# A change to a kernel

A Trainium2 kernel in raw Bass. Each change is traced through the code before it is run; then its result is given, and at the end why.

## The inputs

From the reference program:

~~~python
kernel_name = 'mk_decoder_postln_d1_seqx_r4_3fc7e9'
~~~

The reference program's inputs, by name, type and shape:

~~~text
x: float32 [2, 1024, 256]
ctx_1024: float32 [2, 77, 256]
mask_BxS2_bf1: bool [2, 77]
L0_attn_w_qkv: float32 [256, 768]
L0_attn_w_out: float32 [256, 256]
L0_attn_bandha_gate: float32 [16, 8]
L0_xattn_Wq: float32 [256, 256]
L0_xattn_bq: float32 [256]
L0_xattn_Wk: float32 [256, 256]
L0_xattn_bk: float32 [256]
L0_xattn_Wv: float32 [256, 256]
L0_xattn_bv: float32 [256]
L0_xattn_Wo: float32 [256, 256]
L0_xattn_bo: float32 [256]
L0_ffn_router_w: float32 [256, 16]
L0_ffn_expert_bias: float32 [16]
L0_ffn_shared_w1: float32 [1, 256, 1024]
L0_ffn_shared_w2: float32 [1, 256, 1024]
L0_ffn_shared_w3: float32 [1, 1024, 256]
L0_ffn_routed_w1: float32 [16, 256, 256]
L0_ffn_routed_w2: float32 [16, 256, 256]
L0_ffn_routed_w3: float32 [16, 256, 256]
~~~

## The kernel

This version passes the check below. Parts that the changes do not touch are left out, as marked.

~~~python
from contextlib import ExitStack
import numpy as np
import concourse.bass as bass
from concourse import mybir
ALU = mybir.AluOpType
ACT = mybir.ActivationFunctionType
AX = mybir.AxisListType
F32 = mybir.dt.float32
BF16 = mybir.dt.bfloat16
I32 = mybir.dt.int32
U32 = mybir.dt.uint32
U16 = mybir.dt.uint16
U8 = mybir.dt.uint8
P = 128
B, S, D = 2, 1024, 256
TOK = B * S
HD = 16
SKV = 77
KD = D // P
CH = 512
NCH = TOK // CH
CPB = S // CH
GH = 4
NG = D // HD // GH
NN = B * NG
QT = S // P
TPC = CH // P
NT = TOK // P
FH = 1024
NE, RH, TOPK = 16, 256, 2
# ... lines 31 to 34 left out
LOWEST = -3e38
LATER_KEY = -1e30
RING = 3
ITEMS = 3
QUERY_PARTS = (0, 0, 0, 1, 1, 2)
KEY_PARTS = (0, 1, 2, 0, 1, 0)
STACK = len(QUERY_PARTS) * HD
SMALL = 16 * 13
TALA_CYCLES = (5, 6, 7, 8)
def row_groups(parts):
    runs, r = [], 0
    while r < len(parts):
        n = 1
        step = 0 if r + 1 < len(parts) and parts[r + 1] == parts[r] else 1
        while r + n < len(parts) and parts[r + n] == parts[r] + step * n:
            n += 1
        runs.append((r, r + n, parts[r], 1 if step == 0 else n, n if step == 0 else 1))
        r += n
    return runs
def bf16_bits(x):
    bits = int(np.float32(x).view(np.uint32))
    return (bits + 0x7FFF + ((bits >> 16) & 1)) >> 16
# ... lines 57 to 66 left out
class Attention:
    def __init__(self, causal):
        self.causal = causal
        self.keys = P if causal else SKV
        if causal:
            self.units = []
            for i in range(QT):
                for kc in range(i // TPC + 1):
                    w = min(CH, (i + 1) * P - CH * kc)
                    per = CH // w
                    self.units += [(i, kc, h0, per, w) for h0 in range(0, GH, per)]
            order = ((0, 3, 1, 2), (0, 7, 1, 6, 5, 4, 2, 3))
            self.steps = [(c, j, max(0, j - TPC * c) * P) for c in range(CPB) for j in order[c]]
            self.unit_steps, self.top_step = 8, 9
# ... lines 81 to 89 stand in the diff
        self.last = [max(s for s, e in enumerate(self.steps) if e[0] == c) for c in range(CPB)]
        self.diagonal = [s for s, (c, j, _) in enumerate(self.steps) if causal and j >= TPC * c]
        self.top_row = STACK + self.extra
        self.max_rows, self.exp_rows = STACK + self.extra, STACK + self.extra + 3
# ... lines 94 to 98 left out
    def output_at(self, s, lag):
        return [(back, c) for back in (1, 0) for c in range(CPB) if self.last[c] + lag == s + self.ns * back]
FINISH = {(NCH - 2, 4 + part): (0, part) for part in range(TOPK + 2)}
FINISH.update({(NCH - 1, 4 * n + part): (1 + n, part) for n in range(2) for part in range(TOPK + 2)})
# ... lines 103 to 109 stand in the diff
    xk_parts_d = nc.dram_tensor("xk_parts_d", [3, NN, GH * HD, SKV], BF16, kind="Internal").ap()
    o_self_d = nc.dram_tensor("o_self_d", [NN, P, S], F32, kind="Internal").ap()
    o_cross_d = nc.dram_tensor("o_cross_d", [NN, P, S], F32, kind="Internal").ap()
    slots_x_d = nc.dram_tensor("slots_x_d", [(TILES + 1) * P, D], F32, kind="Internal").ap()
    slots_y_d = nc.dram_tensor("slots_y_d", [TILES * P, D], F32, kind="Internal").ap()
    ctx = ExitStack()
    with ctx:
        def sb(name, shape, dt=F32):
            return ctx.enter_context(nc.sbuf_tensor(name, shape, dt))
        def sem(name):
            return ctx.enter_context(nc.semaphore(name))
        def sems(name, n):
            return [sem(f"{name}{i}") for i in range(n)]
        PS = ctx.enter_context(nc.psum_tensor("PS", [P, 8, CH], F32))
# ... lines 124 to 126 left out
        region_r = sb("region_r", [P, 24576])
        region_s = sb("region_s", [P, 6144])
        region_m = sb("region_m", [P, 6144])
        region_w = sb("region_w", [P, 2560])
        used = {}
        def carve(region, key, shape, dt=F32, parts=P):
            words = int(np.prod(shape)) * (2 if dt == BF16 else 4) // 4
            at = used.get(key, 0)
            used[key] = at + words
            assert at + words <= region.shape[1], (key, at + words)
            flat = region[0:parts, at:at + words]
            if dt != F32:
                flat = flat.bitcast(dt)
            names = "abcde"[:len(shape)]
            if len(shape) == 1:
                return flat
            return flat.rearrange(f"p ({' '.join(names)}) -> p {' '.join(names)}",
                                  **{n: s for n, s in zip(names[1:], shape[1:])})
        rows_flat = rows[:].rearrange("p t d -> p (t d)")
        wqkv_s = carve(rows_flat, "rows", [KD, 3 * D])
        gate_rows = carve(rows_flat, "rows", [2, D])
        phase_s = carve(rows_flat, "rows", [S])
# ... lines 149 to 161 stand in the diff
        o_rec = carve(region_s, "s", [CPB, CH // 32])
        xk_all = carve(region_s, "s", [NN, GH * SKV], BF16)
        xv_all = carve(region_s, "s", [NN, GH * HD])
        fill_row = carve(region_s, "s", [3, B * SKV], BF16, parts=1)
        v_all = feat_b[:].rearrange("p k t -> p (k t)").rearrange("p (n t r) -> p n t r", n=NN, t=QT)
        whole = carve(region_m, "m", [ITEMS, CH])
        rest = carve(region_m, "m", [ITEMS, CH])
# ... lines 169 to 175 stand in the diff
        wv_s = carve(region_w, "w", [KD, D])
        wxo_s = carve(region_w, "w", [KD, D])
        w12_s = region_r[:, 0:NE * KD * 2 * RH].rearrange("p (e k n) -> p e k n", e=NE, k=KD)
# ... lines 179 to 203 left out
        idf = sb("idf", [P, P])
# ... lines 205 to 208 left out
        tops = sb("tops", [P, GH, QT, 2])
        ntop = sb("ntop", [P, P])
# ... lines 211 to 226 left out
        gate_in, wqkv_in, small_in, ident_in, cross_w_in, rows_in = map(sem, (
            "gate_in", "wqkv_in", "small_in", "ident_in", "cross_w_in", "rows_in"))
        xT_in, oT_in, oxT_in = sems("xT_in", NCH), sems("oT_in", NCH), sems("oxT_in", NCH)
        xk_stored, xk_in, ones_rows, zeroed = map(sem, ("xk_stored", "xk_in", "ones_rows", "zeroed"))
# ... lines 231 to 245 stand in the diff
                self.tops_ready = sem(f"{a}_tops_ready")
                self.top_split = sem(f"{a}_top_split")
# ... lines 248 to 254 stand in the diff
                self.o_scaled = sem(f"{a}_o_scaled")
                self.o_ready = sem(f"{a}_o_ready")
                self.o_stored = sems(f"{a}_o_stored", CPB)
        class BlockSignals:
            def __init__(self, a):
                self.out_ready = sem(f"{a}_out_ready")
                self.added = sem(f"{a}_added")
                self.stat_step = sem(f"{a}_stat_step")
                self.var_ready = sem(f"{a}_var_ready")
                self.std_ready = sem(f"{a}_std_ready")
                self.rstd_ready = sem(f"{a}_rstd_ready")
# ... lines 266 to 281 stand in the diff
        slot_stored = sems("slot_stored", 2)
        final_step, out_stored = sem("final_step"), sem("out_stored")
# ... lines 284 to 289 stand in the diff
            sync.dma_start(gate_rows[:, 1, :], gate_pick).then_inc(gate_in, 16)
            sync.dma_start(phase_s, phase).then_inc(gate_in, 16)
            sync.dma_start(wqkv_s, w_qkv.rearrange("(k p) n -> p k n", p=P)).then_inc(wqkv_in, 16)
            xT_v = xT.rearrange("(k p) t -> p k t", p=P)
            for n in range(NCH):
                sync.dma_start(feat_a[:, :, n * CH:(n + 1) * CH], xT_v[:, :, n * CH:(n + 1) * CH]).then_inc(xT_in[n], 16)
            for dst, src in ((idf[:], ident_f), (idb[:].bitcast(U16), ident_b), (causal_s[:].bitcast(U16), causal), (before_s[:], before)):
                sync.dma_start(dst, src).then_inc(ident_in, 16)
            def store_parts(it, n, m, dst_d, tile):
# ... lines 299 to 301 left out
                dst = dst_d[:, g0:g0 + 2, :, c * CH:(c + 1) * CH].rearrange("s g r t -> (g r) s t")
                sync.dma_start(dst, parts[:, it % ITEMS, :, :]).then_inc(parts_stored[it % ITEMS], 16)
# ... lines 304 to 312 stand in the diff
                            src = src.to_broadcast([copies, HD, GH * S])
                        dst = st[r0 * HD:r1 * HD, p, :, :].rearrange("r h t -> r (h t)")
                        sync.dma_start(dst, src).then_inc(s.stacks_in[p], 16)
            def store_output(A, s, dst_d, n, c):
                sync.wait_ge(s.o_ready, CPB * (n + 1) + (c + 1))
                sync.sem_inc(sync_turn, 1)
                dst = dst_d[bass.ds(n, 1), :, c * CH:(c + 1) * CH].rearrange("o r t -> (o r) t")
                sync.dma_start(dst, o_nrm[:, c, :]).then_inc(s.o_stored[c], 16)
            def store_top_rows(A, s, n, p):
# ... lines 322 to 328 stand in the diff
                    g0 = NG * b + 2 * k
                    src = src_d[g0:g0 + 2, :, c * CH:(c + 1) * CH].rearrange("g (h r) t -> (g h) r t", r=32)[:, 0:HD, :]
# ... lines 331 to 351 stand in the diff
                    load_output(in_sems, dst_d, c)
                pair(NN - 2, (NN - 2) % RING, False)
                pair(NN - 1, (NN - 1) % RING, True)
                for c in range(CPB):
                    sync.wait_ge(s.o_stored[c], 16 * (NN + 1))
                    load_output(in_sems, dst_d, CPB + c)
            for n in range(NCH):
                for m in range(4):
                    store_parts(4 * n + m, n, m, (q_parts_d, k_parts_d)[m // KD], m % KD)
# ... lines 361 to 371 stand in the diff
                    g0 = NG * b + 2 * m
                    src = xk_parts[:, :, (B * m + b) * SKV:(B * m + b + 1) * SKV]
                    sync.dma_start(xk_parts_d[:, g0:g0 + 2, :, :].rearrange("s g r t -> (g r) s t"), src).then_inc(xk_stored, 16)
            sync.wait_ge(xk_stored, 16 * KD * B)
            sync.wait_ge(ones_rows, 2)
            for r, part in enumerate(KEY_PARTS):
                src = xk_parts_d[part].rearrange("n (d h) t -> d n (h t)", d=HD)
                sync.dma_start(xk_all[r * HD:(r + 1) * HD, :, :], src).then_inc(xk_in, 16)
            for r in range(3):
                for b in range(B):
                    src = fill_row[:, r, b * SKV:(b + 1) * SKV][:, None, :].to_broadcast([1, NG * GH, SKV])
                    dst = xk_all[STACK + r:STACK + r + 1, NG * b:NG * (b + 1), :].rearrange("o g (h t) -> o (g h) t", h=GH)
                    sync.dma_start(dst, src).then_inc(xk_in, 16)
# ... lines 385 to 396 stand in the diff
            sync.wait_ge(bias_added, NT // TPC)
            for dst, src in ((sw1_s, sw1), (sw2_s, sw2)):
                sync.dma_start(dst, src.rearrange("(k p) n -> p k n", p=P)).then_inc(shared_w_in, 16)
            sync.dma_start(sw3_s, sw3.rearrange("(k p) n -> p k n", p=P)).then_inc(shared_w_in, 16)
            for q in range(4):
                e0, e1 = NE // 4 * q, NE // 4 * (q + 1)
                for w, src in enumerate((rw1, rw2)):
                    dst = w12_s[:, e0:e1, :, w * RH:(w + 1) * RH].rearrange("p e k n -> p (e k) n")
                    sync.dma_start(dst, src[e0:e1].rearrange("e (k p) n -> p (e k) n", p=P)).then_inc(routed_w_in[q], 16)
                dst = w3_s[:, e0:e1, :, :].rearrange("p e k n -> p (e k) n")
                sync.dma_start(dst, rw3[e0:e1].rearrange("e (k p) n -> p (e k) n", p=P)).then_inc(routed_w_in[q], 16)
            def load_slot(j, p):
                src = slots_x_d[bass.ds(j * P, P), :]
# ... lines 410 to 438 left out
        def _(pool):
# ... lines 440 to 446 left out
            def part3(it):
                r = it % ITEMS
                pool.wait_ge(part2_ready, it + 1)
                pool.tensor_tensor(parts[:, r, 2, :], rest[:, r, :], parts[:, r, 1, :], ALU.subtract).then_inc(part3_ready, 1)
            for it in range(N_ITEMS):
                part3(it)
            def stage(A, s, n, p):
                if A.causal:
                    src = v_all[:, bass.ds(n, 1), :, :].rearrange("p o t (h d) -> p (o t) h d", d=HD)
                    pool.tensor_copy(v_st[:, p, :, :, 0:HD], src).then_inc(s.staged, 1)
# ... lines 457 to 464 stand in the diff
                rec = o_rec[:, c, :, None].to_broadcast([P, CH // 32, HD])
                pool.tensor_tensor(blocks, blocks, rec, ALU.mult).then_inc(s.o_scaled, 1)
            def self_attention(A, s):
                def pair(n, p):
                    for st, (_, _, q0) in enumerate(A.steps):
                        if st in A.diagonal:
                            pool.wait_ge(s.exp_done, 2 * (A.ns * n + st + 1))
                            pool.sem_inc(pool_turn, 1)
                            blk = probs[:, st % A.slots, :, q0:q0 + P]
                            pool.affine_select(out=blk, in_=blk, pattern=[[0, GH], [1, P]], compare_op=ALU.is_ge,
                                               fill=zero, base=0, channel_multiplier=-1).then_inc(s.masked, 1)
# ... lines 476 to 528 left out
        def _(act):
# ... lines 530 to 559 left out
            for n in range(NCH):
# ... lines 561 to 566 left out
                for v in range(2):
                    act.wait_ge(v_ready, 2 * n + v + 1)
                    for u in range(2):
                        ins = act.activation(v_all[:, NG * b:NG * (b + 1), TPC * c + 2 * v + u, :],
                                             PS[:, 4 + v, u * D:(u + 1) * D].rearrange("p (g r) -> p g r", g=NG), ACT.Copy)
                    ins.then_inc(v_taken, 1)
# ... lines 573 to 579 stand in the diff
                        for hp in range(2):
                            act.wait_ge(s.scores_ready, 2 * (A.ns * n + st) + hp + 1)
                            act.activation(probs[0:A.keys, st % A.slots, 2 * hp:2 * hp + 2, q0:CH],
                                           PS[0:A.keys, 2 + 2 * hp:4 + 2 * hp, q0:CH], ACT.Exp, scale=SCALE).then_inc(s.exp_done, 1)
                with act.Fori(0, LOOPS) as i:
                    for p in range(RING):
                        exponentials(RING * i + p)
                exponentials(NN - 2)
                exponentials(NN - 1)
# ... lines 589 to 591 left out
                act.activation(std[:], mean_var[:, :, 1], ACT.Sqrt, bias=eps_s[:]).then_inc(g.std_ready, 1)
            def take_turned(g, n):
# ... lines 594 to 600 stand in the diff
                if n:
                    take_turned(n1, n - 1)
                    it = N_ITEMS + KD * (n - 1)
                    part1(it)
# ... lines 605 to 611 stand in the diff
                if n:
                    take_turned(n2, n - 1)
            act.wait_ge(logits_ready, 1)
            act.activation(scores, PS[:, 7, 0:NT * NE].rearrange("p (t e) -> p t e", e=NE), ACT.Sigmoid).then_inc(scores_done, 1)
            def shared_chunk(n):
                for h in range(FH // P):
                    act.wait_ge(hid_ready, 2 * (FH // P) * n + 2 * h + 1)
                    act.wait_ge(hid_done, (FH // P) * n + max(0, h - 1))
                    act.activation(sil[:, h % 2, :], PS[:, 2 * (h % 2), :], ACT.Silu).then_inc(sil_done, 1)
                    chunk, part = FINISH.get((n, h), (0, 0))
# ... lines 622 to 647 left out
        def _(pe):
# ... lines 649 to 653 left out
            for m in range(KD):
                for k in range(KD):
                    mm = pe.matmul(PS[:, 6, m * B * SKV:(m + 1) * B * SKV], wk_s[:, k, m * P:(m + 1) * P], ctxT_s[:, k, :],
                                   start=(k == 0), stop=(k == KD - 1))
            mm.then_inc(ctx_ready, 1)
            for b in range(B):
                for k in range(KD):
                    mm = pe.matmul(PS[0:SKV, 7, b * D:(b + 1) * D], ctxT_s[:, k, b * SKV:(b + 1) * SKV], wv_s[:, k, :],
# ... lines 662 to 665 left out
            for n in range(NCH):
                pe.wait_ge(xT_in[n], 16)
                for m in range(4):
                    if n:
                        pe.wait_ge(whole_ready, 4 * (n - 1) + m + 1)
                    for k in range(KD):
                        mm = pe.matmul(PS[:, m, :], wqkv_s[:, k, m * P:(m + 1) * P], feat_a[:, k, n * CH:(n + 1) * CH],
                                       start=(k == 0), stop=(k == KD - 1))
                    mm.then_inc(projected, 1)
                if n:
                    pe.wait_ge(v_taken, 2 * n)
                for v in range(2):
                    for u in range(2):
                        t0 = n * CH + (2 * v + u) * P
                        for k in range(KD):
# ... lines 681 to 704 stand in the diff
                def turn_tops(n):
                    pe.wait_ge(s.tops_ready, n + 1)
                    pe.transpose(PS[:, A.nu % 2, 0:P], ntop[:], idf[:]).then_inc(s.unit_ready, 1)
                def scores(n, p, st, hp):
                    c, j, q0 = A.steps[st]
# ... lines 710 to 719 stand in the diff
                    if hp == 0:
                        pe.wait_ge(s.exp_done, 2 * (A.ns * n + st + 1))
# ... lines 722 to 741 stand in the diff
                                max_unit(n + 1, p1, k)
                    for st in range(A.ns):
# ... lines 744 to 746 left out
                        for hp in range(2):
                            if st >= A.lag:
                                values(n, p, st - A.lag, hp)
                            elif not first:
                                values(n - 1, q % RING, A.ns + st - A.lag, hp)
                            units(st, 2 + hp)
# ... lines 753 to 762 stand in the diff
                        pair(RING * i + (q + 1), i, q)
                pair(NN - 1, LOOPS, 0)
# ... lines 765 to 767 left out
            def out_projection(g, n, w, in_sems):
                pe.wait_ge(in_sems[n], 16 * KD)
                for t in range(TPC * n, TPC * (n + 1)):
                    if t >= TPC:
                        pe.wait_ge(g.added, t - TPC + 1)
                    for k in range(KD):
                        mm = pe.matmul(PS[:, t % TPC, 0:D], feat_a[:, k, t * P:(t + 1) * P], w[:, k, :],
                                       start=(k == 0), stop=(k == KD - 1))
                    mm.then_inc(g.out_ready, 1)
            def turn(g, n):
                for k in range(KD):
                    if n:
                        pe.wait_ge(g.turned_taken, KD * (n - 1) + k + 1)
                    for u in range(TPC):
                        t = TPC * n + u
                        pe.wait_ge(g.normed, t + 1)
                        mm = pe.transpose(PS[:, 4 + k, u * P:(u + 1) * P], rows[:, t, k * P:(k + 1) * P], idf[:])
                    mm.then_inc(g.turned, 1)
            pe.wait_ge(whole_ready, N_ITEMS)
            pe.wait_ge(v_taken, 2 * NCH)
# ... lines 788 to 794 stand in the diff
                    out_projection(n1, n, wo_s, oT_in)
                if n:
                    turn(n1, n - 1)
                    pe.wait_ge(n1.turned_taken, KD * n)
                    for m in range(KD):
                        if n > 1:
                            pe.wait_ge(whole_ready, N_ITEMS + KD * (n - 2) + m + 1)
                        for k in range(KD):
                            mm = pe.matmul(PS[:, 6 + m, :], wq_s[:, k, m * P:(m + 1) * P], feat_b[:, k, (n - 1) * CH:n * CH],
                                           start=(k == 0), stop=(k == KD - 1))
                        mm.then_inc(projected, 1)
# ... lines 806 to 813 stand in the diff
                    out_projection(n2, n, wxo_s, oxT_in)
                if n:
                    turn(n2, n - 1)
                    pe.wait_ge(n2.turned_taken, KD * n)
                    for t in range(TPC * (n - 1), TPC * n):
                        for k in range(KD):
                            mm = pe.matmul(PS[:, 7, t * NE:(t + 1) * NE], feat_b[:, k, t * P:(t + 1) * P], router_s[:, k, :],
                                           start=(k == 0), stop=(k == KD - 1))
            mm.then_inc(logits_ready, 1)
# ... lines 823 to 830 left out
            def shared_chunk(n):
                hs = FH // P
                for h in range(hs + 1):
                    if h < hs:
                        pe.wait_ge(hid_done, hs * n + max(0, h - 1))
                        for w, ws in enumerate((sw1_s, sw2_s)):
                            for k in range(KD):
                                mm = pe.matmul(PS[:, 2 * (h % 2) + w, :], ws[:, k, h * P:(h + 1) * P],
# ... lines 839 to 920 left out
        def _(v):
# ... lines 922 to 985 left out
            def attention(A, s):
                ring_units = A.nu + 1
                def take_unit(n, k):
                    i, kc, h0, nh, w = A.units[k]
                    v.wait_ge(s.unit_ready, ring_units * n + k + 1)
                    v.tensor_reduce(tops[:, h0:h0 + nh, i, kc], PS[:, k % 2, 0:nh * w].rearrange("p (a w) -> p a w", a=nh),
                                    AX.X, ALU.max).then_inc(s.unit_taken, 1)
                def fold_tops(n):
                    v.wait_ge(s.unit_taken, ring_units * n + A.nu)
                    v.wait_ge(s.unit_ready, ring_units * n)
                    v.tensor_reduce(ntop[:, 0:GH * QT], tops[:].rearrange("p h i c -> p (h i) c"), AX.X, ALU.max,
                                    negate=True).then_inc(s.tops_ready, 1)
                def split_tops(n):
# ... lines 999 to 1011 stand in the diff
                    v.transpose(o_blk[:, c, :], PS[:, 6 + c, :]).then_inc(s.o_taken, 1)
                    v.wait_ge(s.o_taken, CPB * (n + 1) + c + 1)
                    v.reciprocal(o_rec[:, c, :], o_blk[:, c, HD:CH:32]).then_inc(s.rec_ready, 1)
                def give_output(n, c):
                    v.wait_ge(s.o_scaled, CPB * n + c + 1)
                    v.wait_ge(s.o_stored[c], 16 * (n + 1))
                    v.transpose(o_nrm[:, c, :], o_blk[:, c, :]).then_inc(s.o_ready, 1)
                def pair(n):
                    first, last = (isinstance(n, int) and n == e for e in (0, NN - 1))
                    for st in range(A.ns):
# ... lines 1022 to 1031 left out
                            if not (first and back):
                                give_output(n - back, c)
                        if st == A.top_step and not last:
# ... lines 1035 to 1044 stand in the diff
                        pair(RING * i + (q + 1))
                pair(NN - 1)
                if not A.causal:
# ... lines 1048 to 1059 left out
            def add_block(g, n):
                for u in range(TPC):
                    t = TPC * n + u
                    v.wait_ge(g.out_ready, t + 1)
                    v.tensor_tensor(rows[:, t, :], PS[:, u, 0:D], rows[:, t, :], ALU.add).then_inc(g.added, 1)
                moments(g, n)
            def normalise(g, n):
# ... lines 1067 to 1069 left out
                for u in range(TPC):
                    t = TPC * n + u
                    v.tensor_scalar(rows[:, t, :], rows[:, t, :], mean_var[:, u, 0:1], rstd[:, u:u + 1],
                                    ALU.subtract, ALU.mult).then_inc(g.normed, 1)
# ... lines 1074 to 1083 stand in the diff
                    add_block(n1, n)
                if n:
# ... lines 1086 to 1092 stand in the diff
                add_block(n2, n)
                normalise(n2, n)
            steps = 0
# ... lines 1096 to 1268 left out
    cols = _columns()
# ... lines 1270 to 1278 left out
def _operands(inputs):
    g = {k: np.asarray(v) for k, v in inputs.items()}
    cols = _columns()
# ... lines 1282 to 1284 left out
    causal = np.where(key <= query, 0, bf16_bits(LATER_KEY)).astype(np.uint16)
    ops = {
# ... lines 1287 to 1294 left out
        "sw1": g["L0_ffn_shared_w1"][0], "sw2": g["L0_ffn_shared_w2"][0], "sw3": g["L0_ffn_shared_w3"][0],
        "rw1": g["L0_ffn_routed_w1"], "rw2": g["L0_ffn_routed_w2"], "rw3": g["L0_ffn_routed_w3"],
# ... lines 1297 to 1302 stand in the diff
    import concourse.bacc as bacc
    from concourse import mybir as mb
# ... lines 1305 to 1314 left out
~~~

## The check

Each version is built for the chip and then run in the instruction-level simulator with its race detector on. The run must end, and the outputs must be finite and agree with the reference within bounds. A version can fail by a data race, a semaphore race, a deadlock, NaN or inf, wrong values, a read of memory that it has not written, or a refusal by the build. The simulator fills memory that was never written with NaN and refuses most reads of bytes that still belong to an earlier tile.

## Change 1, to the kernel above

~~~diff
--- before.py
+++ after.py
@@ -81,9 +81,9 @@
             self.extra = 0
             self.slots, self.lag, self.take_lag = 4, 2, 3
         else:
-            self.units = [(i, 0, 0, GH, SKV) for i in range(QT)]
+            self.units = []
             self.steps = [(c, 0, 0) for c in range(CPB)]
-            self.unit_steps, self.top_step = 2, 1
+            self.unit_steps, self.top_step = 0, -1
             self.slots, self.lag, self.take_lag = 2, 1, 1
             self.extra = 3
         self.nu, self.ns = len(self.units), len(self.steps)
@@ -103,7 +103,7 @@
 SELF, CROSS = Attention(True), Attention(False)
 def decoder_layer(nc, x, xT, ctxT, mask, w_qkv, gate_raw, gate_pick, phase, w_out, w_q, b_q, w_k, b_k, w_v, b_v,
                   w_o, b_o, router_w, expert_bias, sw1, sw2, sw3, rw1, rw2, rw3,
-                  ident_f, ident_b, causal, before, out):
+                  ident_f, ident_b, causal, before, ones, out):
     q_parts_d = nc.dram_tensor("q_parts_d", [3, NN, GH * HD, S], BF16, kind="Internal").ap()
     k_parts_d = nc.dram_tensor("k_parts_d", [3, NN, GH * HD, S], BF16, kind="Internal").ap()
     xq_parts_d = nc.dram_tensor("xq_parts_d", [3, NN, GH * HD, S], BF16, kind="Internal").ap()
@@ -149,13 +149,16 @@
         mask_b = carve(rows_flat, "rows", [B * SKV])
         xk_rest = carve(rows_flat, "rows", [KD, B * SKV])
         bv_b = carve(rows_flat, "rows", [D])
+        v_st = carve(region_r, "r", [RING, QT, GH, 32])
+        xk_parts = carve(region_r, "r", [3, KD * B * SKV], BF16)
+        bo_b = carve(region_r, "r", [D])
+        ntop_p = carve(region_r, "r", [3, P], BF16)
+        used["rx"] = used["r"]
         q_st = carve(region_r, "r", [RING, GH, S], BF16)
         k_st = carve(region_r, "r", [RING, GH, S], BF16)
-        v_st = carve(region_r, "r", [RING, QT, GH, 32])
-        probs = carve(region_r, "r", [4, GH, CH])
-        xk_parts = carve(region_r, "r", [3, KD * B * SKV], BF16)
-        bo_b = carve(region_r, "r", [D])
-        ntop_p = carve(region_r, "r", [3, P], BF16, parts=GH * QT)
+        probs = carve(region_r, "r", [SELF.slots, GH, CH])
+        xq_all = carve(region_r, "rx", [NN, GH * S], BF16)
+        xprobs = carve(region_r, "rx", [CROSS.slots, GH, CH])
         gate = carve(region_s, "s", [KD, S])
         o_blk = carve(region_s, "s", [CPB, CH])
         o_nrm = carve(region_s, "s", [CPB, CH])
@@ -169,7 +172,7 @@
         parts = carve(region_m, "m", [ITEMS, 3, CH], BF16)
         ctxT_s = carve(region_m, "m", [KD, B * SKV])
         xk_whole = carve(region_m, "m", [KD, B * SKV])
-        ntop_r = carve(region_m, "m", [P], parts=GH * QT)
+        ntop_r = carve(region_m, "m", [P])
         wo_s = carve(region_w, "w", [KD, D])
         wq_s = carve(region_w, "w", [KD, D])
         wk_s = carve(region_w, "w", [KD, D])
@@ -231,15 +234,16 @@
         shared_w_in, routed_w_in = sem("shared_w_in"), sems("routed_w_in", 4)
         gate_sig, gate_prod, gate_ready, gate_out = map(sem, ("gate_sig", "gate_prod", "gate_ready", "gate_out"))
         ctx_ready, ctx_step, v_ready, v_taken = map(sem, ("ctx_ready", "ctx_step", "v_ready", "v_taken"))
-        fill_ready = sem("fill_ready")
         projected, whole_ready, part1_ready, rest_ready, part2_ready, part3_ready = map(sem, (
             "projected", "whole_ready", "part1_ready", "rest_ready", "part2_ready", "part3_ready"))
         parts_stored = sems("parts_stored", ITEMS)
         set_up = sem("set_up")
         iota_ready = sem("iota_ready")
         class Signals:
-            def __init__(self, a):
-                self.stacks_in = sems(f"{a}_stacks_in", RING)
+            def __init__(self, a, causal):
+                if causal:
+                    self.stacks_in = sems(f"{a}_stacks_in", RING)
+                    self.masked = sem(f"{a}_masked")
                 self.staged = sem(f"{a}_staged")
                 self.unit_ready = sem(f"{a}_unit_ready")
                 self.unit_taken = sem(f"{a}_unit_taken")
@@ -248,7 +252,6 @@
                 self.top_rows_in = sem(f"{a}_top_rows_in")
                 self.scores_ready = sem(f"{a}_scores_ready")
                 self.exp_done = sem(f"{a}_exp_done")
-                self.masked = sem(f"{a}_masked")
                 self.values_done = sem(f"{a}_values_done")
                 self.o_taken = sem(f"{a}_o_taken")
                 self.rec_ready = sem(f"{a}_rec_ready")
@@ -266,16 +269,18 @@
                 self.normed = sem(f"{a}_normed")
                 self.turned = sem(f"{a}_turned")
                 self.turned_taken = sem(f"{a}_turned_taken")
-        ss, cs = Signals("self"), Signals("cross")
+        ss, cs = Signals("self", True), Signals("cross", False)
         n1, n2, n3 = BlockSignals("norm1"), BlockSignals("norm2"), BlockSignals("norm3")
         bias_added = sem("bias_added")
+        xq_in = sems("xq_in", B)
+        xtops_turned, xtop_rest = sem("xtops_turned"), sem("xtop_rest")
         pool_turn, sync_turn, vector_turn = sem("pool_turn"), sem("sync_turn"), sem("vector_turn")
         logits_ready, scores_done, route_step, counted, slots_ready, expert_ready = map(sem, (
             "logits_ready", "scores_done", "route_step", "counted", "slots_ready", "expert_ready"))
         counts_ready, counts_taken = sem("counts_ready"), sem("counts_taken")
         scattered, gathered_in = sem("scattered"), sems("gathered_in", NCH)
-        hid_ready, sil_done, hid_done, acc_ready, acc_taken, down_done = map(sem, (
-            "hid_ready", "sil_done", "hid_done", "acc_ready", "acc_taken", "down_done"))
+        hid_ready, sil_done, hid_done, acc_taken, down_done = map(sem, (
+            "hid_ready", "sil_done", "hid_done", "acc_taken", "down_done"))
         slot_in, slot_turned, slot_T, slot_hid, slot_sil, slot_h, slot_hturned, slot_hT, slot_out, slot_y = (
             sems("slot_in", 2), sem("slot_turned"), sem("slot_T"), sem("slot_hid"), sem("slot_sil"), sem("slot_h"),
             sem("slot_hturned"), sem("slot_hT"), sem("slot_out"), sem("slot_y"))
@@ -284,6 +289,7 @@
         block = ctx.enter_context(nc.Block())
         LOOPS = (NN - 2) // RING
         N_ITEMS = 4 * NCH
+        XBANKS = 4
         @block.sync
         def _(sync):
             sync.dma_start(gate_rows[:, 0, :], gate_raw).then_inc(gate_in, 16)
@@ -304,9 +310,8 @@
             def wait_stored(items):
                 for r in range(ITEMS):
                     sync.wait_ge(parts_stored[r], 16 * len(range(r, items, ITEMS)))
-            def load_stacks(A, s, n, p):
-                for st, order, src_d in ((q_st, QUERY_PARTS, q_parts_d if A.causal else xq_parts_d),
-                                         (k_st, KEY_PARTS, k_parts_d))[0:2 if A.causal else 1]:
+            def load_stacks(s, n, p):
+                for st, order, src_d in ((q_st, QUERY_PARTS, q_parts_d), (k_st, KEY_PARTS, k_parts_d)):
                     for r0, r1, s0, count, copies in row_groups(order):
                         src = src_d[s0:s0 + count, bass.ds(n, 1)].rearrange("s o (d h) t -> s (o d) (h t)", d=HD)
                         if copies > 1:
@@ -322,7 +327,7 @@
                 sync.wait_ge(s.top_split, 3 * n + 3)
                 for k in range(3):
                     dst = q_st[A.top_row + k:A.top_row + k + 1, p, :, :].rearrange("o h (i t) -> o (h i) t", t=P)
-                    sync.dma_start(dst, ntop_p[:, k:k + 1, :]).then_inc(s.top_rows_in, 16)
+                    sync.dma_start(dst, ntop_p[0:GH * QT, k:k + 1, :]).then_inc(s.top_rows_in, 16)
             def load_output(in_sems, src_d, n):
                 b, c = divmod(n, CPB)
                 for k in range(KD):
@@ -331,21 +336,20 @@
                     sync.dma_start(feat_a[:, k, n * CH:(n + 1) * CH], src).then_inc(in_sems[n], 16)
             def attention(A, s, dst_d, in_sems):
                 def pair(n, p, last):
-                    if A.causal:
-                        store_output(A, s, dst_d, n, 0)
-                    if not last:
+                    store_output(A, s, dst_d, n, 0)
+                    if A.causal and not last:
                         store_top_rows(A, s, n + 1, (p + 1) % RING)
-                    if not A.causal:
-                        store_output(A, s, dst_d, n, 0)
                     store_output(A, s, dst_d, n, 1)
                 for c in range(CPB):
                     sync.sem_inc(s.o_stored[c], 16)
-                store_top_rows(A, s, 0, 0)
+                if A.causal:
+                    store_top_rows(A, s, 0, 0)
                 with sync.Fori(0, LOOPS) as i:
                     for p in range(RING):
                         n = RING * i + p
-                        sync.wait_ge(s.values_done, A.slots + A.ns * n)
-                        load_stacks(A, s, n + 2, (p + 2) % RING)
+                        if A.causal:
+                            sync.wait_ge(s.values_done, A.slots + A.ns * n)
+                            load_stacks(s, n + 2, (p + 2) % RING)
                         pair(n, p, False)
                 for c in range(CPB):
                     sync.wait_ge(s.o_stored[c], 16 * (NG + 1))
@@ -361,11 +365,15 @@
                 if n == CPB - 1:
                     wait_stored(4 * CPB)
                     sync.wait_ge(set_up, 6)
-                    load_stacks(SELF, ss, 0, 0)
-                    load_stacks(SELF, ss, 1, 1)
+                    load_stacks(ss, 0, 0)
+                    load_stacks(ss, 1, 1)
             wait_stored(N_ITEMS)
             sync.wait_ge(v_ready, 2 * NCH)
             attention(SELF, ss, o_self_d, oT_in)
+            for r in range(3):
+                for n in range(NN):
+                    sync.dma_start(xq_all[STACK + r:STACK + r + 1, n, :].bitcast(U16),
+                                   ones.rearrange("(o t) -> o t", o=1)).then_inc(xq_in[0], 16)
             sync.wait_ge(ctx_step, 13)
             for m in range(KD):
                 for b in range(B):
@@ -385,12 +393,18 @@
             for n in range(NCH):
                 for m in range(KD):
                     store_parts(N_ITEMS + KD * n + m, n, m, xq_parts_d, m)
-                if n == CPB - 1:
-                    wait_stored(N_ITEMS + KD * CPB)
-                    load_stacks(CROSS, cs, 0, 0)
-                    load_stacks(CROSS, cs, 1, 1)
-            wait_stored(N_ITEMS + KD * NCH)
-            sync.wait_ge(ones_rows, 4)
+                if n % CPB == CPB - 1:
+                    wait_stored(N_ITEMS + KD * (n + 1))
+                    b = n // CPB
+                    for r, part in enumerate(QUERY_PARTS):
+                        src = xq_parts_d[part, NG * b:NG * (b + 1)].rearrange("g (d h) t -> d g (h t)", d=HD)
+                        sync.dma_start(xq_all[r * HD:(r + 1) * HD, NG * b:NG * (b + 1), :], src).then_inc(xq_in[b], 16)
+            for b in range(B):
+                sync.wait_ge(cs.top_split, 3 * (b + 1))
+                for k in range(3):
+                    dst = xq_all[CROSS.top_row + k:CROSS.top_row + k + 1, NG * b:NG * (b + 1), :]
+                    dst = dst.rearrange("o g (r t) -> o (g r) t", t=P)
+                    sync.dma_start(dst, ntop_p[:, k:k + 1, :]).then_inc(cs.top_rows_in, 16)
             sync.wait_ge(n1.out_ready, NT)
             attention(CROSS, cs, o_cross_d, oxT_in)
             sync.wait_ge(cs.values_done, CROSS.slots + CROSS.ns * NN)
@@ -457,8 +471,6 @@
                 else:
                     src = xv_all[:, bass.ds(n, 1), :].rearrange("p o (h d) -> p (o h) d", d=HD)
                     pool.tensor_copy(v_st[:, p, 0, :, 0:HD], src).then_inc(s.staged, 1)
-                    keys = k_st[:, p, :, :].rearrange("p h t -> p (h t)")[:, 0:GH * SKV]
-                    pool.tensor_copy(keys, xk_all[:, bass.ds(n, 1), :].rearrange("p o t -> p (o t)")).then_inc(s.staged, 1)
             def scale_output(s, n, c):
                 pool.wait_ge(s.rec_ready, CPB * n + c + 1)
                 blocks = o_blk[:, c, :].rearrange("p (q r) -> p q r", r=32)[:, :, 0:HD]
@@ -573,7 +585,7 @@
             act.wait_ge(v_ready, 2 * NCH)
             act.wait_ge(ctx_step, 13)
             act.dma_start(rows[:], x.rearrange("b (t p) d -> p (b t) d", p=P)).then_inc(rows_in, 16)
-            def attention(A, s):
+            def attention(A, s, probs):
                 def exponentials(n):
                     for st, (c, j, q0) in enumerate(A.steps):
                         act.wait_ge(s.values_done, A.ns * n + (st + 1))
@@ -594,7 +606,7 @@
                 for k in range(KD):
                     act.wait_ge(g.turned, KD * n + k + 1)
                     act.activation(feat_b[:, k, n * CH:(n + 1) * CH], PS[:, 4 + k, :], ACT.Copy).then_inc(g.turned_taken, 1)
-            attention(SELF, ss)
+            attention(SELF, ss, probs)
             for n in range(NCH + 1):
                 if n < NCH:
                     norm(n1, n)
@@ -605,7 +617,7 @@
                     part1(it + 1)
                     part2(it)
                     part2(it + 1)
-            attention(CROSS, cs)
+            attention(CROSS, cs, xprobs)
             for n in range(NCH + 1):
                 if n < NCH:
                     norm(n2, n)
@@ -681,24 +693,20 @@
                             mm = pe.matmul(PS[:, 4 + v, u * D:(u + 1) * D], feat_a[:, k, t0:t0 + P], wqkv_s[:, k, 2 * D:3 * D],
                                            start=(k == 0), stop=(k == KD - 1))
                     mm.then_inc(v_ready, 1)
-            def attention(A, s):
+            def attention(A, s, weights):
                 ring_units = A.nu + 1
-                loads = sum(len(row_groups(o)) for o in ((QUERY_PARTS, KEY_PARTS) if A.causal else (QUERY_PARTS,)))
-                staged = 1 if A.causal else 2
-                def stack_slot(n, turn, p):
+                loads = sum(len(row_groups(o)) for o in (QUERY_PARTS, KEY_PARTS))
+                def stack_slot(turn, p):
                     pe.wait_ge(s.stacks_in[p], 16 * loads * (turn + 1))
-                    if not A.causal:
-                        pe.wait_ge(s.staged, staged * (n + 1))
                 def max_unit(n, p, k):
                     i, kc, h0, nh, w = A.units[k]
                     pe.wait_ge(s.unit_taken, ring_units * n + max(0, k - 1))
                     bank = PS[:, k % 2, :]
                     for a in range(nh):
-                        keys = (k_st[0:A.max_rows, p, h0 + a, kc * CH:kc * CH + w] if A.causal else
-                                k_st[0:A.max_rows, p, :, :].rearrange("p h t -> p (h t)")[:, (h0 + a) * w:(h0 + a + 1) * w])
-                        mm = pe.matmul(bank[:, a * w:(a + 1) * w], q_st[0:A.max_rows, p, h0 + a, i * P:(i + 1) * P], keys,
+                        mm = pe.matmul(bank[:, a * w:(a + 1) * w], q_st[0:A.max_rows, p, h0 + a, i * P:(i + 1) * P],
+                                       k_st[0:A.max_rows, p, h0 + a, kc * CH:kc * CH + w],
                                        start=(a == 0), stop=False, skip_group_check=True)
-                    if A.causal and kc == i // TPC:
+                    if kc == i // TPC:
                         out_ = bank[:, 0:nh * w].rearrange("p (a w) -> p a w", a=nh)[:, :, w - P:w]
                         mm = pe.matmul(out_, idb[:], causal_s[:, 0:nh, :], start=False, stop=True, skip_group_check=True)
                     mm.then_inc(s.unit_ready, 1)
@@ -710,10 +718,14 @@
                     if not (isinstance(n, int) and n == 0 and st == 0):
                         pe.wait_ge(s.exp_done, 2 * (A.ns * n + st) + hp - 1)
                     for h in (2 * hp, 2 * hp + 1):
-                        keys = (k_st[0:A.exp_rows, p, h, j * P:(j + 1) * P] if A.causal else
-                                k_st[0:A.exp_rows, p, :, :].rearrange("p h t -> p (h t)")[:, h * SKV:(h + 1) * SKV])
-                        mm = pe.matmul(PS[0:A.keys, 2 + h, q0:CH], keys,
-                                       q_st[0:A.exp_rows, p, h, c * CH + q0:(c + 1) * CH], start=True, stop=True)
+                        if A.causal:
+                            keys = k_st[0:A.exp_rows, p, h, j * P:(j + 1) * P]
+                            queries = q_st[0:A.exp_rows, p, h, c * CH + q0:(c + 1) * CH]
+                        else:
+                            keys = xk_all[0:A.exp_rows, bass.ds(n, 1), h * SKV:(h + 1) * SKV].rearrange("p o t -> p (o t)")
+                            queries = xq_all[0:A.exp_rows, bass.ds(n, 1), h * S + c * CH:h * S + (c + 1) * CH]
+                            queries = queries.rearrange("p o t -> p (o t)")
+                        mm = pe.matmul(PS[0:A.keys, 2 + h, q0:CH], keys, queries, start=True, stop=True)
                     mm.then_inc(s.scores_ready, 1)
                 def values(n, p, st, hp):
                     c, j, q0 = A.steps[st]
@@ -722,20 +734,21 @@
                         if st in A.diagonal:
                             pe.wait_ge(s.masked, len(A.diagonal) * n + A.diagonal.index(st) + 1)
                         if j == 0:
-                            pe.wait_ge(s.staged, staged * (n + 1))
+                            pe.wait_ge(s.staged, n + 1)
                             pe.wait_ge(s.o_taken, CPB * n + (c + 1))
                     for h in (2 * hp, 2 * hp + 1):
                         mm = pe.matmul(PS[32 * h:32 * h + 32, 6 + c, q0:CH], v_st[0:A.keys, p, j, h, :],
-                                       probs[0:A.keys, st % A.slots, h, q0:CH], start=(j == 0), stop=(st == A.last[c]),
+                                       weights[0:A.keys, st % A.slots, h, q0:CH], start=(j == 0), stop=(st == A.last[c]),
                                        skip_group_check=True)
                     if hp == 1:
                         mm.then_inc(s.values_done, 1)
                 def pair(n, i, q):
                     first, last = (isinstance(n, int) and n == e for e in (0, NN - 1))
                     p, p1 = (q + 1) % RING, (q + 2) % RING
-                    pe.wait_ge(s.top_rows_in, 48 * (n + 1))
-                    if not last:
-                        stack_slot(n + 1, i + (q + 2) // RING, p1)
+                    if A.causal:
+                        pe.wait_ge(s.top_rows_in, 48 * (n + 1))
+                        if not last:
+                            stack_slot(i + (q + 2) // RING, p1)
                     def units(st, quarter):
                         if not last:
                             for k in A.units_of(st, quarter):
@@ -753,10 +766,11 @@
                         if st == A.top_step and not last:
                             turn_tops(n + 1)
                 pe.sem_inc(s.values_done, A.slots)
-                stack_slot(0, 0, 0)
-                for k in range(A.nu):
-                    max_unit(0, 0, k)
-                turn_tops(0)
+                if A.causal:
+                    stack_slot(0, 0)
+                    for k in range(A.nu):
+                        max_unit(0, 0, k)
+                    turn_tops(0)
                 pair(0, 0, -1)
                 with pe.Fori(0, LOOPS) as i:
                     for q in range(RING):
@@ -788,7 +802,7 @@
             pe.wait_ge(ctx_step, 10)
             pe.wait_ge(ident_in, 64)
             pe.wait_ge(set_up, 6)
-            attention(SELF, ss)
+            attention(SELF, ss, probs)
             pe.wait_ge(ss.o_taken, CPB * (NN + 1))
             for n in range(NCH + 1):
                 if n < NCH:
@@ -806,8 +820,23 @@
             pe.wait_ge(n1.added, NT)
             pe.wait_ge(whole_ready, N_ITEMS + KD * NCH)
             pe.wait_ge(xk_in, 16 * (len(KEY_PARTS) + 3 * B))
-            pe.wait_ge(ones_rows, 4)
-            attention(CROSS, cs)
+            pe.wait_ge(xq_in[0], 16 * 3 * NN)
+            rows_ = CROSS.max_rows
+            for b in range(B):
+                pe.wait_ge(xq_in[b], 16 * (len(QUERY_PARTS) + (0 if b else 3 * NN)))
+                with pe.Fori(0, NG) as g:
+                    for i in range(QT):
+                        pe.wait_ge(cs.unit_taken, QT * g + (QT * NG * b + i + 1))
+                        for h in range(GH):
+                            queries = xq_all[0:rows_, bass.ds(g + NG * b, 1), h * S + i * P:h * S + (i + 1) * P]
+                            keys = xk_all[0:rows_, bass.ds(g + NG * b, 1), h * SKV:(h + 1) * SKV]
+                            mm = pe.matmul(PS[:, i % XBANKS, h * SKV:(h + 1) * SKV], queries.rearrange("p o t -> p (o t)"),
+                                           keys.rearrange("p o t -> p (o t)"), start=True, stop=True)
+                        mm.then_inc(cs.unit_ready, 1)
+                pe.wait_ge(cs.tops_ready, b + 1)
+                pe.transpose(PS[:, 4 + b, 0:P], ntop[:], idf[:]).then_inc(xtops_turned, 1)
+            pe.wait_ge(cs.top_rows_in, 16 * 3 * B)
+            attention(CROSS, cs, xprobs)
             pe.wait_ge(cs.o_taken, CPB * (NN + 1))
             for n in range(NCH + 1):
                 if n < NCH:
@@ -999,13 +1028,13 @@
                     v.wait_ge(s.unit_ready, ring_units * (n + 1))
                     v.wait_ge(s.top_rows_in, 48 * n)
                     src = PS[0:GH * QT, A.nu % 2, 0:P]
-                    v.tensor_copy(ntop_p[:, 0, :], src).then_inc(s.top_split, 1)
+                    v.tensor_copy(ntop_p[0:GH * QT, 0, :], src).then_inc(s.top_split, 1)
                     v.wait_ge(s.top_split, 3 * n + 1)
-                    v.tensor_tensor(ntop_r, src, ntop_p[:, 0, :], ALU.subtract).then_inc(s.unit_taken, 1)
+                    v.tensor_tensor(ntop_r[0:GH * QT], src, ntop_p[0:GH * QT, 0, :], ALU.subtract).then_inc(s.unit_taken, 1)
                     v.wait_ge(s.unit_taken, ring_units * (n + 1))
-                    v.tensor_copy(ntop_p[:, 1, :], ntop_r).then_inc(s.top_split, 1)
+                    v.tensor_copy(ntop_p[0:GH * QT, 1, :], ntop_r[0:GH * QT]).then_inc(s.top_split, 1)
                     v.wait_ge(s.top_split, 3 * n + 2)
-                    v.tensor_tensor(ntop_p[:, 2, :], ntop_r, ntop_p[:, 1, :], ALU.subtract).then_inc(s.top_split, 1)
+                    v.tensor_tensor(ntop_p[0:GH * QT, 2, :], ntop_r[0:GH * QT], ntop_p[0:GH * QT, 1, :], ALU.subtract).then_inc(s.top_split, 1)
                 def take_output(n, c):
                     v.wait_ge(s.values_done, A.slots + A.ns * n + A.last[c] + 1)
                     v.wait_ge(s.o_ready, CPB * n + (c + 1))
@@ -1035,10 +1064,11 @@
                             split_tops(n + 1)
                 v.sem_inc(s.o_taken, CPB)
                 v.sem_inc(s.o_ready, CPB)
-                for k in range(A.nu):
-                    take_unit(0, k)
-                fold_tops(0)
-                split_tops(0)
+                if A.causal:
+                    for k in range(A.nu):
+                        take_unit(0, k)
+                    fold_tops(0)
+                    split_tops(0)
                 pair(0)
                 with v.Fori(0, LOOPS) as i:
                     for q in range(RING):
@@ -1074,10 +1104,6 @@
             v.wait_ge(set_up, 6)
             v.wait_ge(zeroed, 32)
             attention(SELF, ss)
-            v.wait_ge(ss.scores_ready, 2 * SELF.ns * NN)
-            v.memset(q_st[STACK:STACK + 3], 1.0).then_inc(ones_rows, 1)
-            v.wait_ge(ss.tops_ready, NN)
-            v.memset(tops[:], LOWEST).then_inc(ones_rows, 1)
             v.wait_ge(rows_in, 16)
             for n in range(NCH + 1):
                 if n < NCH:
@@ -1086,7 +1112,27 @@
                     split(N_ITEMS + KD * (n - 1), [biased(m) for m in range(KD)])
                 if n < NCH:
                     normalise(n1, n)
-            v.wait_ge(ones_rows, 5)
+            v.sem_inc(cs.unit_taken, XBANKS)
+            for b in range(B):
+                with v.Fori(0, NG) as g:
+                    for i in range(QT):
+                        v.wait_ge(cs.unit_ready, QT * g + (QT * NG * b + i + 1))
+                        v.sem_inc(vector_turn, 1)
+                        cols = ntop[:, bass.ds(g * (GH * QT), GH * QT)].rearrange("p (h i) -> p h i", h=GH)[:, :, i]
+                        v.tensor_reduce(cols, PS[:, i % XBANKS, 0:GH * SKV].rearrange("p (h w) -> p h w", h=GH),
+                                        AX.X, ALU.max, negate=True).then_inc(cs.unit_taken, 1)
+                v.wait_ge(cs.unit_taken, XBANKS + QT * NG * (b + 1))
+                v.sem_inc(cs.tops_ready, 1)
+                v.wait_ge(xtops_turned, b + 1)
+                v.wait_ge(cs.top_rows_in, 48 * b)
+                src = PS[:, 4 + b, 0:P]
+                v.tensor_copy(ntop_p[:, 0, :], src).then_inc(cs.top_split, 1)
+                v.wait_ge(cs.top_split, 3 * b + 1)
+                v.tensor_tensor(ntop_r, src, ntop_p[:, 0, :], ALU.subtract).then_inc(xtop_rest, 1)
+                v.wait_ge(xtop_rest, b + 1)
+                v.tensor_copy(ntop_p[:, 1, :], ntop_r).then_inc(cs.top_split, 1)
+                v.wait_ge(cs.top_split, 3 * b + 2)
+                v.tensor_tensor(ntop_p[:, 2, :], ntop_r, ntop_p[:, 1, :], ALU.subtract).then_inc(cs.top_split, 1)
             attention(CROSS, cs)
             for n in range(NCH):
                 v.wait_ge(bias_added, n + 1)
@@ -1297,6 +1343,7 @@
         "ident_f": np.eye(P, dtype=np.float32), "ident_b": np.eye(P, dtype=np.uint16) * np.uint16(bf16_bits(1.0)),
         "causal": np.broadcast_to(causal[:, None, :], (P, GH, P)),
         "before": (np.arange(P)[:, None] < np.arange(P)[None, :]).astype(np.float32),
+        "ones": np.full(GH * S, bf16_bits(1.0), np.uint16),
     }
     return {k: np.ascontiguousarray(v) for k, v in ops.items()}
 def kernel(**inputs):
~~~

### Trace

1. Hunks in the diff's order.
 - `Attention(False)`: `units` empty, `unit_steps, top_step = 0, -1`.
 - New DRAM operand `ones`.
 - `region_r` reordered; `xq_all` and `xprobs` alias `q_st`, `k_st`, `probs`; `ntop_p`, `ntop_r` get 128 partitions.
 - Semaphores: `fill_ready`, `acc_ready`, cross `stacks_in` and `masked` go; `xq_in[0..1]`, `xtops_turned`, `xtop_rest` come. `XBANKS = 4`.
 - Sync: ones rows, query stacks and top rows go into `xq_all` by DMA; cross ring loads and top rows leave `attention`.
 - Pool: the key staging copy goes, one `staged` per pair.
 - Act: `probs` becomes a parameter.
 - PE: cross scores read `xk_all` and `xq_all`; a new max loop uses banks 0 to 3, transposes go to banks 4 and 5.
 - Vector: self slices narrowed, two memsets and the `ones_rows` wait for 5 go, a new reduce and split loop comes.
 - `_operands`: `ones` of 4096 uint16.

2. Space. `v_st` 3072, `xk_parts` 462, `bo_b` 256 and `ntop_p` 192 words make 3982. Then `q_st` 6144, `k_st` 6144, `probs` 8192 end at 24462 of 24576. The other chain is `xq_all` 8*4096/2 = 16384 and `xprobs` 4096, also 24462. In `region_m`: 1536+1536+2304+308+308+128 = 6120 of 6144. Both fit.

3. Can the ones DMAs hit `q_st`, `k_st` or `probs` still in use? They follow `attention(SELF, ...)` on sync, which waits `s.o_stored[c], 16 * (NN + 1)` for both c. The last store follows `o_ready`, which follows the last `values_done`, and PE matmuls complete in program order, as the Trainium skill's TensorE page states. All self reads are finished. `xprobs` is first written after cross `scores_ready`, later still. This aliasing is ordered.

4. Who writes `xq_all` rows? Rows 0 to 95 come from six query-part DMAs per b, rows 96 to 98 from ones, rows 99 to 101 from the tops. `max_rows` = 99 and `exp_rows` = 102, so the max loop omits the tops and the scores include them. `xk_all` rows 99 to 101 were read by the removed full-partition copy to `k_st`, so the passing version had them written; the initialising line is left out. PE waits `xk_in` for 12 DMAs.

5. Query loads: at n = 1, `wait_stored(N_ITEMS + 4)`, then b = 0; at n = 3, `N_ITEMS + 8`, then b = 1. Source `g (d h) t -> d g (h t)` is [16,4,4096], matching the destination. The final n covers the removed wait.

6. Max-unit ring. Vector adds 4 to `unit_taken`. Unit 0 waits 1, unit 4 waits 5 (unit 0 taken), unit 35 (b=1, g=0, i=3) waits 36 (32 units taken), unit 63 waits 64. Bank i % 4 equals unit % 4 since QT = 8. Vector waits u+1 on `unit_ready`. Four `start=True` matmuls share a bank at disjoint 77-column pieces; the skill's PSUM page says the clear touches bits and not data, and no piece accumulates. Banks 0 to 3 are free after `n1.added`, banks 4 and 5 after `n1.turned_taken`, banks 6 and 7 after `whole_ready`.

7. Tops. Column g*32 + h*8 + i becomes that row after the transpose; the destination `(g r) t` has r = h*8 + i, since the flat query index is h*1024 + i*128 + t. It agrees. Vector waits `unit_taken` 36, then 68, before `tops_ready`. Rewriting `ntop` for b = 1 follows `xtops_turned` 1; rewriting `ntop_p` and `ntop_r` follows `top_rows_in` 48, after split 3 of b = 0. PE enters attention after 96, so the score writes to banks 2 to 5 follow every vector read. Each instruction has one PSUM input.

8. Deadlock in the cross ring? `staged` is now n+1 on both sides. Sync waits tops of b before storing outputs, and vector needs only PE for them. `top_step` -1 never matches. `store_output` order c = 0, 1 matches `give_output`. `units_of` is in left-out lines; its behaviour with `unit_steps` 0 cannot be read. No cycle is visible.

9. The removed `ones_rows` waits protected the q-stack memset and `tops`; cross no longer reads either one. Sync still waits for 2. One further increment implied by the old wait for 5 is in left-out lines, and no printed reader depends on it now.

10. `xq_in[0]` takes two kinds of increment: 24 ones DMAs, 384 in all, and six query-part DMAs for b = 0, 96 more. PE executes `pe.wait_ge(xq_in[0], 16 * 3 * NN)`, that is 384, then `16 * (6 + 24)` = 480. Question: does 384 identify the ones DMAs? Sync issues the query parts without waiting for the ones; between them it waits only `ctx_step`, `xk_stored`, `ones_rows` and `parts_stored`. The DMA page states that completion is not FIFO per issuing engine, and that with DMAs sharing a semaphore a later one's early engine increments can fill an earlier count. So 384 can be reached as, say, 320 from ones and 64 from parts. PE arrives after all `whole_ready`, when the b = 0 parts may already be in flight, and nothing orders those increments after this wait.

11. Consequence of step 10 for data: no matmul stands between the two waits, and 480 is the full sum, so the data read is complete. What remains is the wait itself: an intermediate count over unordered DMA increments on one semaphore. `xq_in[1]` totals 96 and is awaited in full. `cs.top_rows_in` at 48 is clean, because the second 48 is issued only after vector has passed that wait and finished the split.

12. Forecast: space, data order, banks, counts and shapes close. The one printed fault is the 384 wait on `xq_in[0]`, which different increments can meet; it is harmless to the values but is the kind of thing a semaphore check reports. Whether it is reported depends on how that check treats transfers from one queue. A semaphore race is somewhat more likely than a pass.

Verdict before the run: it fails with a semaphore race (chance of passing: 46 in 100).

### Result

The version failed with a semaphore race.

~~~text
SemaphoreRace: PE (I-4460) waits for semaphore $208 xq_in0 >= 384, which can be met by SP (I-320) (incremented it to 16), SP (I-321) (incremented it to 32), SP (I-322) (incremented it to 48), SP (I-323) (incremented it to 64), SP (I-324) (incremented it to 80), SP (I-325) (incremented it to 96), SP (I-326) (incremented it to 112), SP (I-327) (incremented it to 128), SP (I-328) (incremented it to 144), SP (I-329) (incremented it to 160), SP (I-330) (incremented it to 176), SP (I-331) (incremented it to 192), SP (I-332) (incremented it to 208), SP (I-333) (incremented it to 224), SP (I-334) (incremented it to 240), SP (I-335) (incremented it to 256), SP (I-336) (incremented it to 272), SP (I-337) (incremented it to 288), SP (I-338) (incremented it to 304), SP (I-339) (incremented it to 320), SP (I-340) (incremented it to 336), SP (I-341) (incremented it to 352), SP (I-342) (incremented it 
~~~

## Trying a fix

Step 10 found this: the message's PE wait for xq_in0 >= 384 is `pe.wait_ge(xq_in[0], 16 * 3 * NN)`, and the SP increments are those of the ones DMAs, cut off at 342. The full wait for 480 already guards every read, so the partial one can go.

~~~diff
--- before.py
+++ after.py
@@ -821,5 +821,4 @@
             pe.wait_ge(whole_ready, N_ITEMS + KD * NCH)
             pe.wait_ge(xk_in, 16 * (len(KEY_PARTS) + 3 * B))
-            pe.wait_ge(xq_in[0], 16 * 3 * NN)
             rows_ = CROSS.max_rows
             for b in range(B):
~~~

`xq_in[0]` is then awaited only at 480, its full total of 24 ones and six query DMAs, and `xq_in[1]` only at its full 96. The matmuls of b = 1 also follow the wait for 480, so their ones rows are covered. No count or space changes. The remaining risk is a second fault hidden behind the first, such as a left-out wait on `staged` or `ones_rows`; a pass is clearly more likely. Chance of passing: 82 in 100.

The patched version passed the check.

The pass confirms that no read needed the deleted wait; the patched version was not run on a chip. The patch cures the fault and gives up nothing of the change. "Guards every read" is false: 480 on `xq_in[0]` leaves the b = 1 query rows to `xq_in[1]` at 96 and the top rows to `cs.top_rows_in` at 96. The forecast's risk over `staged` and `ones_rows` was a guess at left-out lines.

## Why change 1 failed

An increment that a wait does not count is safe if it is ordered after the wait, or after the increments that the wait counted. The b = 0 query parts had neither order. The printed message breaks off before it could name them; that they are the uncounted increments is read from the code, where only they and the ones DMAs raise `xq_in[0]`. The rule is settled from the tools' source and agrees with the Trainium skill's DMA page on shared semaphores.

Before the change, vector's memset of `q_st[STACK:STACK + 3]` set those rows under `ones_rows`, apart from the DMA counts in `stacks_in`.

A chip would probably not be harmed: no matmul stands between the two waits. The patch therefore changes no value that a matmul reads; it takes out a wait whose count did not identify the transfers it was meant for.

The trace in hindsight. The forecast was right. Step 10 decided it, and step 11 rightly found the data complete at the second wait. One step is false in a detail: step 8 says that vector needs only PE for the tops, but for b = 1 vector also waits `v.wait_ge(cs.top_rows_in, 48 * b)`, which sync's own b = 0 row DMAs raise. Sync issues those DMAs before it waits for the b = 1 split, so no cycle follows. The "only" in step 10's list of sync's waits goes beyond the print, since lines 299 to 301 of `store_parts` are left out. The patched version keeps the rest of the change, so its pass, in the simulator, settles the doubt in step 8 about `units_of` with `unit_steps` 0, and those in steps 4 and 9 about `xk_all` rows 99 to 101 and the `ones_rows` increment; all three rested on left-out lines. The doubt in step 12, whether the check would report transfers from one queue, is settled by the message.

To carry over. When a change makes several unordered DMAs increment one semaphore, check each wait on it: a wait for less than the total is a semaphore race unless each increment it does not count is ordered after the wait or after the increments it counts. A later wait for the total guards the data but does not remove the race.
